# A change to a kernel

A Trainium2 kernel in raw Bass. Each change is traced through the code before it is run; then its result is given, and at the end why.

## The inputs

The reference program's inputs, by name, type and shape:

~~~text
x: float32 [16, 224, 512]
ctx_1024: float32 [16, 750, 512]
L0_attn_wq: float32 [512, 512]
L0_attn_aq: float32 [16, 512]
L0_attn_bq: float32 [512, 16]
L0_attn_wk: float32 [512, 512]
L0_attn_ak: float32 [16, 512]
L0_attn_bk: float32 [512, 16]
L0_attn_wv: float32 [512, 512]
L0_attn_av: float32 [16, 512]
L0_attn_bv: float32 [512, 16]
L0_attn_wo: float32 [512, 512]
L0_attn_ao: float32 [16, 512]
L0_attn_bo: float32 [512, 16]
L0_xattn_sa_wq: float32 [512, 512]
L0_xattn_sa_bq: float32 [512]
L0_xattn_sa_wk: float32 [512, 512]
L0_xattn_sa_bk: float32 [512]
L0_xattn_sa_wv: float32 [512, 512]
L0_xattn_sa_bv: float32 [512]
L0_xattn_ln1_g: float32 [512]
L0_xattn_ln1_b: float32 [512]
L0_xattn_ca_wq: float32 [512, 512]
L0_xattn_ca_bq: float32 [512]
L0_xattn_ca_wk: float32 [512, 512]
L0_xattn_ca_bk: float32 [512]
L0_xattn_ca_wv: float32 [512, 512]
L0_xattn_ca_bv: float32 [512]
L0_xattn_ln2_g: float32 [512]
L0_xattn_ln2_b: float32 [512]
L0_xattn_fc1_w: float32 [512, 2048]
L0_xattn_fc1_b: float32 [2048]
L0_xattn_fc2_w: float32 [2048, 512]
L0_xattn_fc2_b: float32 [512]
L0_xattn_ln3_g: float32 [512]
L0_xattn_ln3_b: float32 [512]
L0_ffn_w1: float32 [2048, 512]
L0_ffn_b1: float32 [2048]
L0_ffn_w2: float32 [512, 2048]
L0_ffn_b2: float32 [512]
~~~

## The kernel

This version passes the check below. Parts that the changes do not touch are left out, as marked.

~~~python
from contextlib import ExitStack
import math
import concourse.bass as bass
from concourse import mybir
ALU = mybir.AluOpType
ACT = mybir.ActivationFunctionType
AX = mybir.AxisListType
F32 = mybir.dt.float32
F16 = mybir.dt.float16
BF16 = mybir.dt.bfloat16
P = 128
D = 512
DC = D // P
T = 224
HD = 32
GH = P // HD
G = D // P
TILES = (0, T - P)
S_ACT = 16.0
S_W = 256.0
UNSPLIT = 1.0 / (S_ACT * S_W)
RESPLIT = S_ACT * UNSPLIT
S_QK = S_ACT * S_ACT
ROOT = math.sqrt(HD)
EXP_SCALE = 1.0 / (S_QK * ROOT)
LIFT = math.log(4096.0) * ROOT
MASK_LHS, MASK_RHS = 1024.0, -60000.0
EPS = 1e-5
MAGIC = 1.5 * 2.0 ** 23
VW = 2 * HD + 1
ST_RING = 3
FF = 2048
class Semaphores(ExitStack):
    def __init__(self):
        super().__init__()
        self.handles = []
    def enter_context(self, context):
        self.handles.append(super().enter_context(context))
        return self.handles[-1]
class Batch:
    def __init__(self, first, i=None, turns=1):
        self.first, self.i, self.turns = first, i, turns
        self.par = first % 2
    def __add__(self, n):
        return Batch(self.first + n, self.i, self.turns)
    def exists(self, total):
        return self.i is not None or 0 <= self.first < total
    def val(self, f):
        v = f(self.first)
        if self.i is None:
            return v
        step = f(self.first + 2) - v
        assert all(f(self.first + 2 * t) == v + step * t for t in range(self.turns)) and v >= 0, (v, step)
        return self.i * step + v if step else v
    def number(self):
        return self.first if self.i is None else self.i * 2 + self.first
def wait(eng, sem, value):
    if not isinstance(value, int) or value > 0:
        eng.wait_ge(sem, value)
def wait_apart(eng, sem, value, passed):
    wait(eng, sem, value)
    if not isinstance(value, int):
        eng.sem_inc(passed, 1)
# ... lines 64 to 76 left out
class WeightSplit:
    def __init__(self, nc, sems, st, tag, pieces, loras, ring, ps=None):
        def sem(name):
            return sems.enter_context(nc.semaphore(f"{tag}_{name}"))
        self.pieces, self.loras, self.ring, self.ps = pieces, loras, ring, ps
        self.w_loaded = [sem(f"w_loaded{n}") for n in range(ring)]
        self.ab_loaded, self.w_hi_done, self.w_lo_done = sem("ab_loaded"), sem("w_hi_done"), sem("w_lo_done")
        self.lora_full, self.merged = sem("lora_full"), sem("merged")
        self.n_lora = sum(x is not None for x in loras)
        self.stage = st.enter_context(nc.sbuf_tensor(f"{tag}_stage", [P, ring, 4, 512], F32))
        if self.n_lora:
            self.ab = st.enter_context(nc.sbuf_tensor(f"{tag}_ab", [16, self.n_lora, 2, 512], F32))
    def sync(self, sp):
        for n, lora in enumerate(self.loras):
            if lora is not None:
                for k in range(2):
                    sp.dma_start(self.ab[:, n, k, :], lora[k]).then_inc(self.ab_loaded, 16)
        for n, (src, _, _) in enumerate(self.pieces):
            if n >= self.ring:
                sp.wait_ge(self.w_lo_done, n - self.ring + 1)
            sp.dma_start(self.stage[:, n % self.ring], src).then_inc(self.w_loaded[n % self.ring], 16)
    def tensor(self, pe):
        for n in range(self.n_lora):
            if n == 0:
                pe.wait_ge(self.ab_loaded, 32 * self.n_lora)
            else:
                pe.wait_ge(self.merged, n)
            for c in range(4):
                last = pe.matmul(self.ps[:, c, :], self.ab[:, n, 0, c * P:(c + 1) * P], self.ab[:, n, 1, :],
                                 start=True, stop=True)
            last.then_inc(self.lora_full, 1)
        pe.wait_ge(self.w_lo_done, len(self.pieces))
    def scalar(self, act):
        for n, (_, hi, _) in enumerate(self.pieces):
            if self.loras[n] is not None:
                act.wait_ge(self.merged, n + 1)
            else:
                act.wait_ge(self.w_loaded[n % self.ring], 16 * (n // self.ring + 1))
            act.mul(hi, self.stage[:, n % self.ring], S_W).then_inc(self.w_hi_done, 1)
    def vector(self, dve):
        for n, (_, hi, lo) in enumerate(self.pieces):
            stage = self.stage[:, n % self.ring]
            dve.wait_ge(self.w_loaded[n % self.ring], 16 * (n // self.ring + 1))
            if self.loras[n] is not None:
                dve.wait_ge(self.lora_full, n + 1)
                dve.scalar_tensor_tensor(stage, self.ps[:, :, :], 1.0 / 16, stage,
                                         ALU.mult, ALU.add).then_inc(self.merged, 1)
                dve.wait_ge(self.merged, n + 1)
            dve.wait_ge(self.w_hi_done, n + 1)
            dve.scalar_tensor_tensor(lo, stage, S_W, hi, ALU.mult, ALU.subtract).then_inc(self.w_lo_done, 1)
def attention(nc, sems, tag, x_in, kv_in, x_out, w, loras, biases, norm, causal, full_slots):
    NB = x_in.shape[0]
    cross = kv_in is not None
    has_wo = len(w) == 4
    KT = kv_in.shape[1] if cross else T
    NCH = 6 if cross else 2
    KC = KT // NCH
    QTILES = (2 if cross else 1) * GH
    PAIRS = NCH // 2 * GH
    HALF = PAIRS // 2
    split_slots = [s for s in range(2) if s not in full_slots]
    N_SPLIT, N_FULL = len(split_slots), len(full_slots)
    O_WIDTH = [HD + 1 if s in full_slots else VW for s in range(2)]
    O_AT = [0, O_WIDTH[0]]
    OW = sum(O_WIDTH)
    st = ExitStack()
    def sb(name, shape, dt):
        return st.enter_context(nc.sbuf_tensor(f"{tag}_{name}", shape, dt))
    def sem(name):
        return sems.enter_context(nc.semaphore(f"{tag}_{name}"))
    with st:
        w_hi = sb("w_hi", [P, DC, 512 * len(w)], F16)
        w_lo = sb("w_lo", [P, DC, 512 * len(w)], F16)
        ps_all = st.enter_context(nc.psum_tensor(f"{tag}_ps", [P, 8, 512], F32))
# ... lines 151 to 166 left out
        vf = sb("vf", [KC, G, NCH, 2 * N_FULL, HD + 1], F32) if N_FULL else None
# ... lines 168 to 198 left out
        spill = nc.dram_tensor(f"{tag}_spill", [2, P, 2 * T + 2 * KT], F16).ap()
# ... lines 200 to 205 left out
        proj_full, proj_hi, proj_free = sem("proj_full"), sem("proj_hi"), sem("proj_free")
# ... lines 207 to 217 left out
        IN_JOBS = ({0: ["x0", "x1"], 1: ["c0", "c1"], 2: ["c2", "c3"], 3: ["c4", "c5"]} if cross
                   else {2: ["x0", "x1"]})
        UNIT_JOBS = ["q", "k0", "k1", "v0", "v1"] if cross else ["qk", "v0"]
        HALVED = ["k0", "k1", "v0"] if cross else []
        LAST_K = "k1" if cross else "qk"
        STACK_DMAS = 5
        LAST_V = "v1" if cross else "v0"
        OUT_JOBS = {1: ["ot0", "ot1"], 2: ["y0", "y1"]} if has_wo else {}
        UNSPLIT_JOBS = ["y0", "y1", "row"]
        ALL_JOBS = [k for d in (IN_JOBS, OUT_JOBS) for ks_ in d.values() for k in ks_] + UNIT_JOBS + ["row"]
        AHEAD = 2 if cross else 1
        NORM_STEP = 3 if has_wo else 1
        STORE_STEP = 1 if has_wo else 3
        def prologue():
            def inputs(b):
                for g in sorted(IN_JOBS):
                    for kind in IN_JOBS[g]:
                        yield kind, Batch(b), 0, 0
            def loads(b):
                yield "load", Batch(b), 0, 0
                for n in range(3 if cross else 0):
                    yield "load c", Batch(b), 0, n
# ... lines 240 to 243 left out
            def unit(g):
                for kind in UNIT_JOBS:
                    if kind in HALVED:
                        yield kind, Batch(0), g, "first half"
                    yield kind, Batch(0), g, 0
                yield "spill", Batch(0), g, 0
                yield "stack", Batch(0), g, 0
# ... lines 251 to 327 left out
        def epilogue():
            yield "evacuate", Batch(NB - 1), G - 1, 1
            for g in sorted(OUT_JOBS):
                for kind in OUT_JOBS[g]:
                    yield kind, Batch(NB - 1), 0, 0
            if has_wo:
                yield "store", Batch(NB - 2), 0, 0
            yield "norm", Batch(NB - 1), 0, 0
            yield "apply", Batch(NB - 1), 0, 0
            yield "store", Batch(NB - 1), 0, 0
# ... lines 338 to 343 left out
        for kind, b, g, n in whole:
# ... lines 345 to 348 left out
        def run(eng, perform):
            for event in prologue():
                perform(*event)
            def body(b):
                for g in range(G):
                    for event in step(b, g):
                        perform(*event)
            over_batches(eng, NB, body)
            for event in epilogue():
                perform(*event)
        def job_no(kind, b, g):
            return b.val(lambda k: job_index[kind, k, g]), job_index[kind, b.first, g] % 2
        def no(b, g, per_unit, n):
            return b.val(lambda k: (G * k + g) * per_unit + n)
        def slot(n):
            return n % HALF % 2
        def head(n):
            return n // HALF + 2 * slot(n)
        def chunk(n):
            return n % HALF // 2 * 2
        def p_buffer(n):
            return n % 4 if N_SPLIT != 1 else n % 4 // 2
        def split_no(g, n):
            return (g * PAIRS + n) // (2 // N_SPLIT) + 1
        def probabilities_ready(b, g, n):
            if slot(n) in full_slots:
                return exp_done, no(b, g, PAIRS, n + 1)
            return lo_done, b.val(lambda k: G * k * PAIRS * N_SPLIT // 2 + split_no(g, n))
        def st_bank(g, n):
            m = g * PAIRS + n
            return 1 if not cross and m == G * PAIRS - 1 else m % ST_RING
        def st_free(b, g, n):
            m = g * PAIRS + n
            back = next(d for d in range(1, G * PAIRS) if st_bank(0, (m - d) % (G * PAIRS)) == st_bank(g, n))
            if m < back and b.i is None and b.first == 0:
                return exp_done, 0
            past = m - back
            return probabilities_ready(b + (past // (G * PAIRS)), past // PAIRS % G, past % PAIRS)
        def done_before(b, g, per_unit, n, ring):
            return b.val(lambda k: max((G * k + g) * per_unit + n - ring + 1, 0))
        def inputs_split(k):
            return job_index[kv_name, k, 0] if cross or k < 2 else job_index[LAST_V, k - 1, 3]
        def stack_count(b, g, own):
            return b.val(lambda k: 16 * STACK_DMAS * ((G * k + g) // 2 + own))
        def destination(kind, b, g, part):
# ... lines 394 to 414 left out
            return vs[:, g, c0:c1, :, cols] if N_SPLIT else None, KC, (c1 - c0) * P, dict(c=c1 - c0, h=GH)
        def slot_heads(values, slots):
            return values[:, :, 2 * slots[0]:2 * slots[-1] + 2, :]
        def source(kind, b, g, bank):
            _, parts, n, dims = destination(kind, b, g, 0)
            ps = ps_proj[0:parts, bank, 0:n]
            if dims is None:
                return ps
            if "h" in dims:
                return ps.rearrange("p (c h t) -> p c h t", **dims)
            return ps.rearrange("p (c t) -> p c t", **dims)
        def job_scale(kind):
            return S_ACT if kind[0] in "xco" else RESPLIT
        block = st.enter_context(nc.Block())
        @block.sync
        def _(sp):
            if biases is not None:
                sp.dma_start(b_row[:, :], biases[:, 0:2 * D]).then_inc(bias_in, 16)
            def perform(kind, b, g, part):
# ... lines 434 to 454 left out
                elif kind == "residual":
                    if has_wo:
                        wait_apart(sp, proj_free, b.val(lambda k: job_index["y1", k - 2, 0] + 1 if k >= 2 else 0),
                                   passed)
                    else:
# ... lines 460 to 463 left out
                elif kind == "spill":
                    wait_apart(sp, proj_free, b.val(lambda k: job_index[LAST_K, k, g] + 1), passed)
                    wait(sp, stacked[g % 2], stack_count(b, g, 0))
                    sp.dma_start(spill[g % 2], proj[:, g % 2, :]).then_inc(spilled[g % 2], 16)
                elif kind == "stack":
                    sp.wait_ge(spilled[g % 2], b.val(lambda k: 16 * ((G * k + g) // 2 + 1)))
                    heads = spill[g % 2].rearrange("(h d) n -> d h n", d=HD)
                    sp.dma_start(qk_stack[0:HD, g], heads[:, :, T:2 * T + KT]).then_inc(stacked[g % 2], 16)
                    for r, q_at in ((HD, T), (2 * HD, 0)):
                        sp.dma_start(qs[r:r + HD, g], heads[:, :, q_at:q_at + T]).then_inc(stacked[g % 2], 16)
                        sp.dma_start(ks[r:r + HD, g], heads[:, :, 2 * T + KT:]).then_inc(stacked[g % 2], 16)
                elif kind == "row":
                    wait(sp, proj_free, b.val(lambda k: job_index[kind, k, g] + 1))
                    sp.dma_start(qs[96:97, g, :, :], mrow[:, g % 2, :]).then_inc(mrow_in[g % 2], 16)
                elif kind == "store":
# ... lines 479 to 487 left out
        def _(pe):
            pe.wait_ge(const_pool, 1)
            pe.wait_ge(const_dve, 1)
            def transposes(bank, n, tiles):
                for rows, chunks, at in tiles:
                    for c in range(chunks):
                        k = rows.shape[0]
                        last = pe.transpose(ps_proj[:, bank, c * n + at:c * n + at + k],
                                            rows[:, c * P:(c + 1) * P], ident[0:k, 0:k])
                return last
            def split_product(out, left, right, first=True, halves=(0, 1)):
                for c in range(DC):
                    if c // (DC // 2) in halves:
                        for n, (i, j) in enumerate(((0, 0), (0, 1), (1, 0))):
                            mm = pe.matmul(out, left(i, c), right(j, c), start=first and c == 0 and n == 0,
                                           stop=c == DC - 1 and n == 2)
                return mm
            def perform(kind, b, g, n):
# ... lines 506 to 510 left out
                elif kind in ALL_JOBS:
                    job, bank = job_no(kind, b, g)
                    halves = (0, 1) if kind not in HALVED else (0,) if n == "first half" else (1,)
                    if 0 in halves:
                        wait(pe, proj_free, b.val(lambda k: max(job_index[kind, k, g] - 1, 0)))
                    w_part = (w_hi, w_lo)
                    if kind in ("x0", "x1"):
# ... lines 518 to 535 left out
                    elif kind in ("y0", "y1"):
                        pe.wait_ge(proj_free, b.val(lambda k: job_index["ot1", k, 0] + 1))
                        q0 = TILES[int(kind[1])]
                        last = split_product(ps_proj[:, bank, :], lambda i, c: ot[:, i, c, q0:q0 + P],
                                             lambda j, c: w_part[j][:, c, 3 * D:4 * D])
                    else:
                        pe.wait_ge(proj_free, b.val(lambda k: inputs_split(k) + 1))
                        if kind[0] == "v":
                            c0, c1 = (0, min(4, NCH)) if kind == "v0" else (4, NCH)
# ... lines 545 to 567 left out
                elif kind == "max":
# ... lines 569 to 577 left out
                    else:
                        wait(pe, max_done, done_before(b, g, QTILES, n, 2))
                        for t in range(2):
# ... lines 581 to 585 left out
                            last = pe.matmul(ps_qk[:, n % 2, t * T + k0:t * T + k1],
                                             qs[0:96, g, n, TILES[t]:TILES[t] + P], ks[0:96, g, n, k0:k1],
                                             start=not first, stop=not causal or first)
                            if causal and not first:
                                last = pe.matmul(ps_qk[:, n % 2, t * T + TILES[t]:t * T + T], mask_eye[:, :],
                                                 mask_q[:, t, TILES[t]:T], start=False, stop=True)
                    last.then_inc(qk_full, 1)
                elif kind == "scores":
# ... lines 594 to 596 left out
                    bank = st_bank(g, n)
                    h, c0 = head(n), chunk(n)
                    for c in (c0, c0 + 1):
                        first = causal and c > 0
                        q0, at = (c * KC if causal else 0), (c - c0) * T
                        if first:
                            pe.matmul(ps_st[0:KC, bank, at:at + T], mask_eye[0:KC, 0:KC], mask_k[:, c, :],
                                      start=True, stop=False)
                        last = pe.matmul(ps_st[0:KC, bank, at + q0:at + T], ks[:, g, h, c * KC:(c + 1) * KC],
                                         qs[:, g, h, q0:T], start=not first, stop=not causal or first)
                        if causal and not first:
                            last = pe.matmul(ps_st[0:KC, bank, at:at + KC], mask_eye[0:KC, 0:KC],
                                             mask_k[:, c, 0:KC], start=False, stop=True)
                    last.then_inc(st_full, 1)
                elif kind == "values":
                    if n % HALF == 0:
                        wait(pe, pv_evac, no(b, g, 2, n // HALF))
                    if n == 0:
                        pe.wait_ge(proj_free, b.val(lambda k: job_index[LAST_V, k, g] + 1))
                    pe.wait_ge(*probabilities_ready(b, g, n))
                    s, c0, buf = slot(n), chunk(n), p_buffer(n)
                    for c in (c0, c0 + 1):
                        for t, q0 in enumerate(TILES):
                            at = (c - c0) * T + q0
                            first = n % HALF == 0 and c == 0 and t == 0
                            final = n % HALF == HALF - 1 and c == NCH - 1 and t == 1
                            if s in full_slots:
                                last = pe.matmul(ps_pv[:, t, O_AT[s]:O_AT[s] + HD + 1], p_full[:, buf, at:at + P],
                                                 vf[:, g, c, 2 * full_slots.index(s) + n // HALF, :],
                                                 start=first, stop=final)
                                continue
                            both = [(p_hi[:, buf, at:at + P], VW), (p_lo[:, buf, at:at + P], HD + 1)]
                            for k, (left, cols) in enumerate(both if c == 0 else both[::-1]):
                                last = pe.matmul(ps_pv[:, t, O_AT[s]:O_AT[s] + cols], left,
                                                 vs[:, g, c, 2 * split_slots.index(s) + n // HALF, 0:cols],
                                                 start=first and k == 0, stop=final and k == 1)
                    last.then_inc(pv_done, 1)
            run(pe, perform)
        @block.scalar
        def _(act):
            act.wait_ge(const_dve, 1)
            def perform(kind, b, g, n):
                if n == "first half":
                    return
                if kind == "weights":
                    weights.scalar(act)
                elif kind in ALL_JOBS and kind not in UNSPLIT_JOBS:
                    job, bank = job_no(kind, b, g)
                    if kind in ("q", "qk"):
                        wait(act, spilled[g % 2], b.val(lambda k: 16 * ((G * k + g) // 2)))
                    act.wait_ge(proj_full, b.val(lambda k: job_index[kind, k, g] + 1))
                    out, src = destination(kind, b, g, 0)[0], source(kind, b, g, bank)
                    if kind[0] == "v":
                        if N_FULL:
                            c0, c1 = (0, min(4, NCH)) if kind == "v0" else (4, NCH)
                            last = act.mul(vf[:, g, c0:c1, :, 0:HD], slot_heads(src, full_slots), RESPLIT)
                        if N_SPLIT:
                            last = act.mul(out, slot_heads(src, split_slots), RESPLIT)
                        last.then_inc(proj_hi, 1)
                    else:
                        act.mul(out, src, job_scale(kind)).then_inc(proj_hi, 1)
                elif kind == "scores":
                    act.wait_ge(st_full, no(b, g, PAIRS, n + 1))
                    wait(act, pv_done, done_before(b, g, PAIRS, n, 4))
                    scores = ps_st[0:KC, st_bank(g, n), 0:2 * T]
                    if slot(n) in full_slots:
                        act.activation(p_full[:, p_buffer(n), :], scores, ACT.Exp, scale=EXP_SCALE
                                       ).then_inc(exp_done, 1)
                    else:
                        act.activation(p_hi[:, p_buffer(n), :], scores, ACT.Exp, scale=EXP_SCALE)
                        act.activation(scores, scores, ACT.Exp, scale=EXP_SCALE).then_inc(exp_done, 1)
                elif kind == "evacuate":
                    act.wait_ge(pv_done, no(b, g, PAIRS, HALF * (n + 1)))
                    if n == 0:
                        wait(act, o_done, done_before(b, g, 1, 0, 2))
                        wait(act, rden_done, done_before(b, g, 1, 0, 2))
                    act.copy(o_raw[:, g % 2, :, OW * n:OW * (n + 1)], ps_pv).then_inc(pv_evac, 1)
            run(act, perform)
        @block.vector
        def _(dve):
            if N_SPLIT:
                dve.memset(vs[:, :, :, :, HD:HD + 1], S_ACT)
            if N_FULL:
                dve.memset(vf[:, :, :, :, HD:HD + 1], S_ACT)
            dve.memset(ks[96:97, :, :, :], S_QK).then_inc(const_dve, 1)
            if biases is not None:
                dve.wait_ge(bias_in, 16)
                dve.tensor_scalar(b_pair[0:1, :], b_row[:, :], S_W, None, ALU.mult).then_inc(b_split, 1)
                dve.wait_ge(b_split, 1)
                dve.scalar_tensor_tensor(b_lo[:, :], b_row[:, :], S_W, b_pair[0:1, :], ALU.mult,
                                         ALU.subtract).then_inc(b_split, 1)
                dve.memset(ones[:, :], S_ACT).then_inc(b_split, 1)
            def perform(kind, b, g, n):
                if n == "first half":
                    return
                if kind == "weights":
                    weights.vector(dve)
                elif kind in ALL_JOBS:
                    job, bank = job_no(kind, b, g)
                    if kind[0] == "y":
                        t = int(kind[1])
                        dve.wait_ge(proj_full, b.val(lambda k: job_index[kind, k, g] + 1))
                        if t == 0:
                            wait(dve, yn_done, b.val(lambda k: 2 * k))
                            dve.wait_ge(x_res_in[b.par], b.val(lambda k: 32 * (k // 2 + 1)))
                        last = dve.scalar_tensor_tensor(z[:, t, :], ps_proj[:, bank, :], UNSPLIT,
                                                        x_res[:, b.par, t, :], ALU.mult, ALU.add)
                        last.then_inc(proj_free, 1)
                    elif kind == "row":
                        dve.wait_ge(proj_full, b.val(lambda k: job_index[kind, k, g] + 1))
                        wait(dve, mrow_in[g % 2], b.val(lambda k: 16 * ((G * k + g) // 2)))
                        dve.tensor_scalar(mrow[:, g % 2, :], ps_proj[0:GH, bank, 0:T], -1.0 / S_QK, LIFT,
                                          ALU.mult, ALU.add).then_inc(proj_free, 1)
                    elif kind[0] == "v" and not N_SPLIT:
                        dve.wait_ge(proj_hi, b.val(lambda k: hi_index[kind, k, g] + 1))
                        dve.sem_inc(proj_free, 1)
                    else:
                        dve.wait_ge(proj_hi, b.val(lambda k: hi_index[kind, k, g] + 1))
                        src = source(kind, b, g, bank)
                        if kind[0] == "v":
                            src = slot_heads(src, split_slots)
                        dve.scalar_tensor_tensor(destination(kind, b, g, 1)[0], src,
                                                 job_scale(kind), destination(kind, b, g, 0)[0],
                                                 ALU.mult, ALU.subtract).then_inc(proj_free, 1)
                elif kind == "max":
                    dve.wait_ge(qk_full, no(b, g, QTILES, n + 1))
                    if cross:
                        h, t = n // 2, n % 2
                        dve.tensor_reduce(mx[:, g, t, h:h + 1], ps_qk[:, :, 0:KT // 2], AX.XY, ALU.max
                                          ).then_inc(max_done, 1)
                    else:
                        dve.tensor_reduce(mx[:, g, :, n], ps_qk[:, n % 2, 0:2 * T].rearrange("p (t k) -> p t k", t=2),
                                          AX.X, ALU.max).then_inc(max_done, 1)
                elif kind == "scores" and slot(n) in split_slots:
                    dve.wait_ge(exp_done, no(b, g, PAIRS, n + 1))
                    buf = p_buffer(n)
                    dve.tensor_tensor(p_lo[:, buf, :], ps_st[0:KC, st_bank(g, n), 0:2 * T], p_hi[:, buf, :],
                                      ALU.subtract).then_inc(lo_done, 1)
                elif kind == "evacuate" and n == 1:
                    dve.wait_ge(pv_evac, no(b, g, 2, 2))
                    wait(dve, o_done, done_before(b, g, 1, 0, 2))
                    halves = o_raw[:, g % 2, :, :].rearrange("p t (j v) -> p t j v", j=2)
                    for s in range(2):
                        last = dve.reciprocal(rden[:, g % 2, s, :, :].unsqueeze(3),
                                              halves[:, :, :, O_AT[s] + HD:O_AT[s] + HD + 1])
                    last.then_inc(rden_done, 1)
                elif kind == "norm":
                    if has_wo:
                        dve.wait_ge(proj_free, b.val(lambda k: job_index["y1", k, 0] + 1))
                    else:
                        dve.wait_ge(z_done, b.val(lambda k: k + 1))
# ... lines 748 to 753 left out
                elif kind == "apply":
# ... lines 755 to 759 left out
                    for t in range(2):
                        dve.tensor_scalar((y if norm is None else yn)[:, t, :], z[:, t, :], mv[:, t, 0:1],
                                          rstd[:, t:t + 1], ALU.subtract, ALU.mult).then_inc(yn_done, 1)
            run(dve, perform)
        @block.gpsimd
        def _(pool):
            pool.memset(neghalf[:, :], -0.5)
            if causal:
                pool.memset(mask_q[:, :, :], 0.0)
                pool.memset(mask_k[:, :, :], 0.0)
                pool.memset(mask_eye[:, :], 0.0)
            pool.memset(ident[:, :], 0.0).then_inc(masks_clear, 1)
            pool.wait_ge(masks_clear, 1)
            if causal:
                for t, q0 in enumerate(TILES):
                    pool.affine_select(out=mask_q[:, t, :], in_=mask_q[:, t, :], compare_op=ALU.is_ge,
                                       fill=MASK_RHS, base=q0, pattern=[[-1, T]], channel_multiplier=1)
                for c in range(NCH):
                    pool.affine_select(out=mask_k[:, c, :], in_=mask_k[:, c, :], compare_op=ALU.is_ge,
                                       fill=MASK_RHS, base=-c * KC, pattern=[[1, T]], channel_multiplier=-1)
# ... lines 780 to 788 left out
            def perform(kind, b, g, n):
                if kind == "evacuate" and n == 1:
# ... lines 791 to 793 left out
                    for s in split_slots:
                        at = O_AT[s]
                        pool.tensor_tensor(o_sum[:, split_slots.index(s), :, :, :], halves[:, :, :, at:at + HD],
                                           halves[:, :, :, at + HD + 1:at + VW], ALU.add).then_inc(osum_done, 1)
                    wait(pool, osum_done, no(b, g, N_SPLIT, N_SPLIT))
                    pool.wait_ge(rden_done, no(b, g, 1, 1))
# ... lines 800 to 839 left out
class BiasSplit:
    def __init__(self, nc, sems, st, tag, biases):
        self.biases = biases
        self.row_in, self.hi_done, self.lo_done, self.lo_placed = (
            sems.enter_context(nc.semaphore(f"{tag}_{n}")) for n in ("row_in", "row_hi", "row_lo", "row_placed"))
        self.rows = [st.enter_context(nc.sbuf_tensor(f"{tag}_row{n}", [1, pair.shape[1]], F32))
                     for n, (_, pair) in enumerate(biases)]
        self.lows = [st.enter_context(nc.sbuf_tensor(f"{tag}_low{n}", [1, pair.shape[1]], F16))
                     for n, (_, pair) in enumerate(biases)]
    def sync(self, sp):
        for row, (src, _) in zip(self.rows, self.biases):
            sp.dma_start(row[:, :], src).then_inc(self.row_in, 16)
    def placed(self, sp):
        sp.wait_ge(self.lo_done, len(self.biases))
        for low, (_, pair) in zip(self.lows, self.biases):
            sp.dma_start(pair[1:2, :], low[:, :]).then_inc(self.lo_placed, 16)
        sp.wait_ge(self.lo_placed, 16 * len(self.biases))
    def vector(self, dve):
        dve.wait_ge(self.row_in, 16 * len(self.biases))
        for row, (_, pair) in zip(self.rows, self.biases):
            dve.tensor_scalar(pair[0:1, :], row[:, :], S_W, None, ALU.mult).then_inc(self.hi_done, 1)
        dve.wait_ge(self.hi_done, len(self.biases))
        for row, low, (_, pair) in zip(self.rows, self.lows, self.biases):
            dve.scalar_tensor_tensor(low[:, :], row[:, :], S_W, pair[0:1, :], ALU.mult, ALU.subtract
                                     ).then_inc(self.lo_done, 1)
class TernaryWeights:
    STEPS = 4
    def __init__(self, nc, sems, st, tag, mats, w_mean):
        def sem(name):
            return sems.enter_context(nc.semaphore(f"{tag}_{name}"))
# ... lines 870 to 873 left out
        self.stages = [st.enter_context(nc.sbuf_tensor(f"{tag}_stage{n}", [P, DC * FF], F32))
                       for n in range(len(mats))]
        self.sums = st.enter_context(nc.sbuf_tensor(f"{tag}_sums", [P, len(mats)], F32))
        self.inverse = st.enter_context(nc.sbuf_tensor(f"{tag}_inverse", [P, len(mats)], F32))
        self.ones = st.enter_context(nc.sbuf_tensor(f"{tag}_ones", [P, P], F32))
        self.ps = st.enter_context(nc.psum_tensor(f"{tag}_ps", [P, 512], F32))
    def sync(self, sp):
        for n, (src, _) in enumerate(self.mats):
            sp.dma_start(self.stages[n][:, :].rearrange("p (c n) -> p c n", c=src.shape[1]), src
                         ).then_inc(self.w_in[n], 16)
    def tensor(self, pe):
        pe.wait_ge(self.ones_set, 1)
        for n in range(len(self.mats)):
            pe.wait_ge(self.sums_done, n + 1)
            if n:
                pe.wait_ge(self.step, self.STEPS * (n - 1) + 1)
            pe.matmul(self.ps[:, 0:1], self.ones[:, :], self.sums[:, n:n + 1], start=True, stop=True
                      ).then_inc(self.total_full, 1)
    def scalar(self, act):
        for n, (_, out) in enumerate(self.mats):
            act.wait_ge(self.w_in[n], 16)
            act.activation(out, self.stages[n][:, :], ACT.Abs, accum_out=self.sums[:, n:n + 1]
                           ).then_inc(self.sums_done, 1)
# ... lines 897 to 899 left out
            def link(instruction, k):
                instruction.then_inc(self.step, 1)
                dve.wait_ge(self.step, self.STEPS * n + k)
# ... lines 903 to 909 left out
def feed_forward(nc, sems, tag, x_in, x_skip, x_out, fc1, fc1_b, fc2, fc2_b, norm, bit1, bit1_b, bit2, bit2_b):
    T, TILES = 2 * P, (0, P)
    x_in, x_skip, x_out = (a.rearrange("b t d -> (b t) d").rearrange("(n t) d -> n t d", t=T)
                           for a in (x_in, x_skip, x_out))
    NB = x_in.shape[0]
    FC = FF // P
    FB = FF // 512
    st = ExitStack()
    def sb(name, shape, dt):
        return st.enter_context(nc.sbuf_tensor(f"{tag}_{name}", shape, dt))
    def sem(name):
        return sems.enter_context(nc.semaphore(f"{tag}_{name}"))
    with st:
# ... lines 923 to 934 left out
        with ExitStack() as stages:
# ... lines 936 to 940 left out
            b1_in = stages.enter_context(nc.sbuf_tensor(f"{tag}_b1_in", [P, FC], F32))
# ... lines 942 to 944 left out
            def _(sp):
                sp.dma_start(b1_in[:, :], fc1_b).then_inc(b1_loaded, 16)
                bias_split.sync(sp)
                ternary.sync(sp)
                split.sync(sp)
                bias_split.placed(sp)
            @block.tensor
            def _(pe):
                ternary.tensor(pe)
            @block.scalar
            def _(act):
                ternary.scalar(act)
                split.scalar(act)
            @block.vector
            def _(dve):
                dve.wait_ge(b1_loaded, 16)
                dve.tensor_scalar(b1_cols[:, :], b1_in[:, :], S_ACT, None, ALU.mult)
                bias_split.vector(dve)
                ternary.vector(dve)
                split.vector(dve)
# ... lines 965 to 988 left out
        ps_f = st.enter_context(nc.psum_tensor(f"{tag}_ps_f", [P, 2, 512], F32))
        ps_c = st.enter_context(nc.psum_tensor(f"{tag}_ps_c", [P, 2, 512], F32))
        ps_g = st.enter_context(nc.psum_tensor(f"{tag}_ps_g", [P, 2, 512], F32))
        ps_d = st.enter_context(nc.psum_tensor(f"{tag}_ps_d", [P, 2, 512], F32))
# ... lines 993 to 1003 left out
        F_JOBS = ["x0", "x1"] + [f"f{n}" for n in range(FC // 2)]
        G_JOBS = ["xq"] + [f"g{n}" for n in range(2 * FB)] + [f"h{n}" for n in range(FC // 4)]
        NF, NG = len(F_JOBS), len(G_JOBS)
        C0_PARTS = [f"c0 part {n}" for n in range(2 * FB)]
        def step(b):
            def is_(n):
                return (b + n).exists(NB)
# ... lines 1011 to 1053 left out
        def run(eng, perform):
            def body(b):
                for event in step(b):
                    perform(*event)
            over_batches(eng, NB, body)
            body(Batch(NB))
            body(Batch(NB + 1))
        def nth(b, per_batch, n):
            return b.val(lambda k: per_batch * k + n)
        def ring(b, per_batch, n):
            return b.val(lambda k: max(per_batch * k + n - 1, 0))
        def f_bank(b, kind):
            return (NF * b.par + F_JOBS.index(kind)) % 2
        def g_bank(b, kind):
            return (NG * b.par + G_JOBS.index(kind)) % 2
        X_DVE, X_POOL, X_ACT = 15, 7, 2
        H_DVE, H_POOL = 10, 1
        Y_DVE, Y_POOL = 3, 3
        block = st.enter_context(nc.Block())
        @block.sync
        def _(sp):
            def perform(kind, b):
# ... lines 1076 to 1080 left out
                elif kind == "skip":
                    if b.i is None and b.first == 0:
                        for dst, src in ((gain, norm[0]), (shift, norm[1]), (bb1, bit1_b), (bb2, bit2_b)):
                            sp.dma_start(dst[:, :], src.partition_broadcast(P)).then_inc(vectors_in, 16)
                    wait_apart(sp, x_pool, b.val(lambda k: max(X_POOL * (k - 1) + 4, 0)), passed)
                    for t, q0 in enumerate(TILES):
# ... lines 1087 to 1205 left out
        def _(dve):
            dve.memset(ones[:, :], S_ACT).then_inc(const_dve, 1)
            def link(instruction, chain, b, per_batch, n):
                instruction.then_inc(chain, 1)
                wait_apart(dve, chain, nth(b, per_batch, n), passed)
            def row_stats(rows, which, chain, b, per_batch, n):
                for t in range(2):
                    last = dve.bn_stats(stats[:, which, t, :], rows[:, t, :])
                link(last, chain, b, per_batch, n)
                for t in range(2):
                    last = dve.bn_aggr(mv[:, which, t, :], stats[:, which, t, :])
                last.then_inc(chain, 1)
            def normalize(out, rows, which):
                for t in range(2):
                    last = dve.tensor_scalar(out[:, t, :], rows[:, t, :], mv[:, which, t, 0:1],
                                             rstd[:, which, t:t + 1], ALU.subtract, ALU.mult)
                return last
            def scales(which, chain, b, per_batch, n, pool_chain, pool_count, columns):
                src = square_sum[:, which, :, 0:columns]
                link(dve.tensor_reduce(ms[:, which, :], src, AX.X, ALU.add), chain, b, per_batch, n)
                dve.tensor_scalar(ms[:, which, :], ms[:, which, :], 1.0 / (D if which == 0 else FF), EPS,
                                  ALU.mult, ALU.add).then_inc(chain, 1)
                dve.wait_ge(pool_chain, pool_count)
                link(dve.tensor_tensor(clipped[:, which, :], peak[:, which, :], rms[:, which, :], ALU.mult),
# ... lines 1230 to 1237 left out
            def perform(kind, b):
# ... lines 1239 to 1245 left out
                elif kind in ("c0", "c1"):
# ... lines 1247 to 1251 left out
                    dve.scalar_tensor_tensor(z[:, t, :], ps_c[:, t, :], UNSPLIT, x_rows[:, b.par, t, :],
                                             ALU.mult, ALU.add).then_inc(z_done, 1)
                elif kind == "norm3":
                    if b.i is None and b.first == 0:
# ... lines 1256 to 1286 left out
                elif kind in G_JOBS:
# ... lines 1288 to 1290 left out
                    dve.scalar_tensor_tensor(hg[:, n // FB, cols], ps_g[:, bank, :], to_real[:, 0, n // FB:n // FB + 1],
                                             bb1[:, cols], ALU.mult, ALU.add).then_inc(g_free, 1)
                elif kind[0:4] == "gelu":
                    n = int(kind[4])
# ... lines 1295 to 1311 left out
                elif kind in ("d0", "d1"):
# ... lines 1313 to 1316 left out
                    dve.scalar_tensor_tensor(z2[:, t, :], ps_d[:, t, :], to_real[:, 1, t:t + 1], x5[:, t, :],
                                             ALU.mult, ALU.add).then_inc(z2_done, 1)
                elif kind == "last":
                    dve.wait_ge(y_pool, nth(b, Y_POOL, 1))
# ... lines 1321 to 1327 left out
        def _(pool):
# ... lines 1329 to 1337 left out
            def link(instruction, chain, b, per_batch, n):
                instruction.then_inc(chain, 1)
                wait_apart(pool, chain, nth(b, per_batch, n), passed)
            def root(which, chain, b, per_batch, n):
                link(pool.tensor_scalar(ve[:, which, :], mv[:, which, :, 1], EPS, None, ALU.add), chain, b, per_batch, n)
                pool.tensor_tensor(rstd[:, which, :], ve[:, which, :], neghalf[:, :], ALU.pow).then_inc(chain, 1)
            def rows_of(vector):
                return vector[:, :].unsqueeze(1).to_broadcast([P, 2, D])
            def perform(kind, b):
# ... lines 1347 to 1351 left out
                    wait_apart(pool, x_dve, nth(b, X_DVE, 2), passed)
                    root(0, x_pool, b, X_POOL, 1)
                elif kind == "apply3":
                    wait_apart(pool, x_dve, nth(b, X_DVE, 3), passed)
                    link(pool.tensor_tensor(z[:, :, :], z[:, :, :], rows_of(gain), ALU.mult), x_pool, b, X_POOL, 3)
                    pool.wait_ge(skip_done, nth(b, 1, 1))
                    pool.tensor_tensor(z[:, :, :], z[:, :, :], skip_rows[:, :, :], ALU.add).then_inc(x_pool, 1)
                elif kind == "norm5":
                    wait_apart(pool, x_dve, nth(b, X_DVE, 5), passed)
                    root(1, x_pool, b, X_POOL, 5)
                elif kind == "x_scale":
                    wait_apart(pool, x_dve, nth(b, X_DVE, 9), passed)
                    pool.tensor_tensor(rms[:, 0, :], ms[:, 0, :], neghalf[:, :], ALU.pow).then_inc(x_pool, 1)
                elif kind == "h_scale":
                    wait_apart(pool, h_dve, nth(b, H_DVE, 4), passed)
                    pool.tensor_tensor(rms[:, 1, :], ms[:, 1, :], neghalf[:, :], ALU.pow).then_inc(h_pool, 1)
                elif kind == "d1":
                    wait_apart(pool, z2_done, nth(b, 2, 2), passed)
                    link(pool.tensor_tensor(z2[:, :, :], z2[:, :, :], rows_of(bb2), ALU.add), y_pool, b, Y_POOL, 1)
                elif kind == "last":
                    wait_apart(pool, y_dve, nth(b, Y_DVE, 2), passed)
                    root(2, y_pool, b, Y_POOL, 2)
            run(pool, perform)
def decoder_layer(nc, x, ctx, attn, loras, sa, sa_bias, ln1, ca, ca_bias, ln2, fc1, fc1_b, fc2, fc2_b, ln3,
                  bit1, bit1_b, bit2, bit2_b, out):
    x1, x2, x3 = (nc.dram_tensor(n, list(x.shape), F32).ap() for n in ("x1", "x2", "x3"))
    phases = [
        lambda sems: attention(nc, sems, "causal", x, None, x1, attn, loras, None, None, True, (0,)),
        lambda sems: attention(nc, sems, "self", x1, None, x2, sa, [None] * 3, sa_bias, ln1, False, (0,)),
        lambda sems: attention(nc, sems, "cross", x2, ctx, x3, ca, [None] * 3, ca_bias, ln2, False, (0,)),
        lambda sems: feed_forward(nc, sems, "ffn", x3, x1, out, fc1, fc1_b, fc2, fc2_b, ln3,
                                  bit1, bit1_b, bit2, bit2_b)]
    for n, phase in enumerate(phases):
        with Semaphores() as sems:
            phase(sems)
            if n + 1 < len(phases):
                with nc.Block() as block:
                    @block.sync
                    def _(sp):
                        for handle in sems.handles:
                            sp.sem_clear(handle)
def kernel(**inputs):
    import numpy as np
    import concourse.bacc as bacc
    from concourse.bass_utils import run_bass_kernel_spmd
    nc = bacc.Bacc("TRN2", target_bir_lowering=False, num_devices=1)
    arrays = {}
    def give(name, a):
        a = np.ascontiguousarray(a)
        arrays[name] = a
        return nc.dram_tensor(name, a.shape, mybir.dt.from_np(a.dtype), kind="ExternalInput").ap()
    def row(prefix, *names):
        return give(prefix + "_row", np.concatenate([inputs[n] for n in names]).reshape(1, -1))
    x, ctx = give("x", inputs["x"]), give("ctx", inputs["ctx_1024"])
    attn = [give("attn_w" + n, inputs["L0_attn_w" + n].T) for n in "qkvo"]
    loras = [(give("attn_a" + n, inputs["L0_attn_a" + n]), give("attn_b" + n, inputs["L0_attn_b" + n].T))
             for n in "qkvo"]
    sa = [give("sa_w" + n, inputs["L0_xattn_sa_w" + n]) for n in "qkv"]
    ca = [give("ca_w" + n, inputs["L0_xattn_ca_w" + n]) for n in "qkv"]
    sa_bias = row("sa_b", *["L0_xattn_sa_b" + n for n in "qkv"])
    ca_bias = row("ca_b", *["L0_xattn_ca_b" + n for n in "qkv"])
    ln1, ln2, ln3 = ((row(f"ln{k}_g", f"L0_xattn_ln{k}_g"), row(f"ln{k}_b", f"L0_xattn_ln{k}_b")) for k in (1, 2, 3))
    fc1, fc2 = give("fc1", inputs["L0_xattn_fc1_w"]), give("fc2", inputs["L0_xattn_fc2_w"])
    fc1_b = give("fc1_b_columns", np.asarray(inputs["L0_xattn_fc1_b"]).reshape(-1, P).T)
# ... lines 1416 to 1418 left out
    out = nc.dram_tensor("out", inputs["x"].shape, F32, kind="ExternalOutput").ap()
    decoder_layer(nc, x, ctx, attn, loras, sa, sa_bias, ln1, ca, ca_bias, ln2, fc1, fc1_b, fc2, fc2_b, ln3,
                  bit1, bit1_b, bit2, bit2_b, out)
    result = run_bass_kernel_spmd(nc, [arrays], core_ids=[0])
    return result.results[0]["out"]
~~~

## The check

Each version is built for the chip and then run in the instruction-level simulator with its race detector on. The run must end, and the outputs must be finite and agree with the reference within bounds. A version can fail by a data race, a semaphore race, a deadlock, NaN or inf, wrong values, a read of memory that it has not written, or a refusal by the build. The simulator fills memory that was never written with NaN and refuses most reads of bytes that still belong to an earlier tile.

## Change 1, to the kernel above

~~~diff
--- before.py
+++ after.py
@@ -649,7 +649,7 @@
                     if kind[0] == "v":
                         if N_FULL:
                             c0, c1 = (0, min(4, NCH)) if kind == "v0" else (4, NCH)
-                            last = act.mul(vf[:, g, c0:c1, :, 0:HD], slot_heads(src, full_slots), RESPLIT)
+                            last = act.mul(vf[:, g, c0:c1, 0:2, 0:HD], slot_heads(src, full_slots[0:1]), RESPLIT)
                         if N_SPLIT:
                             last = act.mul(out, slot_heads(src, split_slots), RESPLIT)
                         last.then_inc(proj_hi, 1)
@@ -709,7 +709,10 @@
                                           ALU.mult, ALU.add).then_inc(proj_free, 1)
                     elif kind[0] == "v" and not N_SPLIT:
                         dve.wait_ge(proj_hi, b.val(lambda k: hi_index[kind, k, g] + 1))
-                        dve.sem_inc(proj_free, 1)
+                        c0, c1 = (0, min(4, NCH)) if kind == "v0" else (4, NCH)
+                        dve.tensor_scalar(vf[:, g, c0:c1, 2:4, 0:HD],
+                                          slot_heads(source(kind, b, g, bank), full_slots[1:2]), RESPLIT, None,
+                                          ALU.mult).then_inc(proj_free, 1)
                     else:
                         dve.wait_ge(proj_hi, b.val(lambda k: hi_index[kind, k, g] + 1))
                         src = source(kind, b, g, bank)
@@ -1376,9 +1379,9 @@
                   bit1, bit1_b, bit2, bit2_b, out):
     x1, x2, x3 = (nc.dram_tensor(n, list(x.shape), F32).ap() for n in ("x1", "x2", "x3"))
     phases = [
-        lambda sems: attention(nc, sems, "causal", x, None, x1, attn, loras, None, None, True, (0,)),
-        lambda sems: attention(nc, sems, "self", x1, None, x2, sa, [None] * 3, sa_bias, ln1, False, (0,)),
-        lambda sems: attention(nc, sems, "cross", x2, ctx, x3, ca, [None] * 3, ca_bias, ln2, False, (0,)),
+        lambda sems: attention(nc, sems, "causal", x, None, x1, attn, loras, None, None, True, ()),
+        lambda sems: attention(nc, sems, "self", x1, None, x2, sa, [None] * 3, sa_bias, ln1, False, ()),
+        lambda sems: attention(nc, sems, "cross", x2, ctx, x3, ca, [None] * 3, ca_bias, ln2, False, (0, 1)),
         lambda sems: feed_forward(nc, sems, "ffn", x3, x1, out, fc1, fc1_b, fc2, fc2_b, ln3,
                                   bit1, bit1_b, bit2, bit2_b)]
     for n, phase in enumerate(phases):
~~~

### Trace

1. The diff, in order.
 - Scalar block, "v" jobs, `N_FULL` branch: `act.mul` now writes `vf[:, g, c0:c1, 0:2, 0:HD]` from the heads of `full_slots[0:1]` only.
 - Vector block, "v" jobs with `not N_SPLIT`: `dve.sem_inc(proj_free, 1)` becomes a `dve.tensor_scalar` that reads the same projection bank, writes `vf[:, g, c0:c1, 2:4, 0:HD]` and increments `proj_free`.
 - `decoder_layer`: causal and self go from `(0,)` to `()`, cross goes to `(0, 1)`. This moves `N_SPLIT`, `N_FULL`, `O_WIDTH`, `O_AT`, `OW`, `p_buffer`, `split_no`, and which of `vs`, `vf`, `p_hi`, `p_lo`, `p_full` are used.

2. Derived constants.
 - Causal and self: `split_slots = [0, 1]`, `N_SPLIT = 2`, `N_FULL = 0`, `O_WIDTH = [65, 65]`, `O_AT = [0, 65]`, `OW = 130`, `PAIRS = 4`, `HALF = 2`.
 - Cross: `N_SPLIT = 0`, `N_FULL = 2`, `O_WIDTH = [33, 33]`, `OW = 66`, `PAIRS = 12`, `HALF = 6`.
 - Two t rows of 130 fp32 are 1040 bytes, which fits one 2 KiB bank. The definition of `ps_pv` is left out.

3. Hunk 1: do the shapes and heads match? Only cross reaches it, since `N_FULL` is 0 elsewhere. `source` gives `[KC, c, 4, 32]`. `slot_heads(src, (0,))` takes heads 0:2, so source and output are both `[KC, c, 2, 32]`. With `head(n) = n // HALF + 2 * slot(n)`, slot 0 owns heads 0 and 1. The values matmul reads `2 * full_slots.index(s) + n // HALF`, which is 0 or 1 for slot 0. For "v0" c is 0:4 and for "v1" 4:6. They agree.

4. Hunk 2: shape and legality. `full_slots[1:2]` is `(1,)`, so the slice is 2:4; output `[KC, c, 2, 32]` matches. `vf` is allocated `2 * N_FULL = 4` wide, so 2:4 is inside. The values matmul for slot 1 reads indices 2 and 3, heads 2 and 3. VectorE may read one tensor from PSUM, and the output is fp32 in SBUF. The form `tensor_scalar(out, in, const, None, ALU.mult)` already appears for `b_pair`. The scale `RESPLIT` equals the scalar side's.

5. Does the new read meet ACT or PE in the same PSUM bank? The Trainium skill's PSUM page says that two engines in one bank and quadrant at once raise a collision, reads included. ACT reads the bank in `act.mul(...)` and `last.then_inc(proj_hi, 1)` fires on its completion; there is now one instruction in that group, so it is the one carrying the increment. DVE waits `proj_hi >= hi_index + 1` first. PE rewrites the bank after `proj_free >= job_index - 1`, which counts the job two back as freed; that increment now rides the DVE instruction itself. The bank is handed PE, ACT, DVE, PE without overlap.

6. Are both halves of `vf` in place before PE reads them? PE at `n == 0` waits `proj_free >= job_index[LAST_V] + 1`, with `LAST_V = "v1"`. Reaching that count needs the DVE write for v1, and DVE had waited for ACT's write. v0 comes earlier on both. The column `HD` comes from `dve.memset(vf[:, :, :, :, HD:HD + 1], S_ACT)`, ahead of the `ks` memset that raises `const_dve`, which PE waits for.

7. Can the DVE write overtake the previous batch's readers of `vf[:, g]`? The v job's matmuls for batch k+1 raise `proj_full`; ACT waits for that and DVE waits for ACT. Matmuls complete in program order, and the event order puts the values of batch k unit g before the next batch's v job for that unit, as the existing ACT write to `vf` already needs. The lines of `step` are left out. The new write stands strictly later than the ACT write, so it gets the same protection through `proj_hi`.

8. `N_SPLIT = 0`: does any division by zero run? `split_no` has `2 // N_SPLIT`, but `probabilities_ready` returns `exp_done` first when `slot(n) in full_slots`, always true in cross. `destination` returns `vs[...] if N_SPLIT else None`, and `out` is used only under `if N_SPLIT`. The final `else` of the DVE job branch, which calls `slot_heads(src, split_slots)` for v, is shadowed by the `not N_SPLIT` branch. In the pool, the loop over `split_slots` is empty and `wait(pool, osum_done, no(b, g, 0, 0))` evaluates to 0, so no wait is emitted; `val` has step 0 and returns the integer. Pool then waits `rden_done`, and DVE raised that after `pv_evac` reached 2 per unit, so `o_raw` is complete. The allocations of `o_sum`, `vs`, `p_hi`, `p_lo` are left out.

9. Cross probabilities by hand. Pairs 0, 1, 2, 3 use `p_buffer` 0, 1, 2, 3; pair 4 takes buffer 0 and ACT waits `pv_done` through `done_before(b, g, PAIRS, n, 4)`, count n - 3 = 1, which is pair 0 done. Pair 11 uses buffer 3 after count 8, pair 7 done. PE's values wait `exp_done >= n + 1`. Score banks wait `exp_done` of the last user; only ACT reads them now, so that suffices. `p_full` needs four buffers; its line is left out.

10. Causal and self probabilities. `split_no(g, n) = (g * 4 + n) // 1 + 1`: unit 0 gives 1, 2, 3, 4, and unit 3 pair 3 gives 16. The batch base is `G * k * PAIRS * 2 // 2 = 16k`. DVE raises `lo_done` once for each pair in both slots, so counts match. Buffers `n % 4` are 0 to 3, reused under the same distance-4 `pv_done` wait. DVE writes `p_lo` after `exp_done`, hence after ACT's wait. Every pair now follows the chain that slot 1 followed.

11. Does this close a cycle? For a score bank PE now waits `lo_done` of an earlier pair; DVE raises it in that pair's "scores" event, needing only `exp_done`, which needs that pair's `st_full` and the `pv_done` of the pair four back. Every such dependency points backwards in the event list. For m = 15 bank 1 was last used by 13; for m = 1 of the next batch, by 15. The fallback `return exp_done, 0` is skipped by `wait` at 0.

12. PSUM accumulation in `ps_pv`. Split slot 0 opens with `start` at c = 0, t = 0, k = 0 over columns 0:65; the bank's bits clear, and t = 1 and slot 1 overwrite on first touch. At c = 0 the VW-wide product comes first, so `p_lo` adds to 33 columns already written. In cross, slot 0 opens over 33 columns, and slot 1 at column 33 overwrites on clear bits. `final` falls on odd n = `HALF - 1`, slot 1, as before.

13. Evacuation. `act.copy` moves `OW` columns at `OW * n`; `halves` splits by j = 2. The reciprocal reads column 32 and `O_AT[1] + 32`: 97 of 130, or 65 of 66, both sums. The pool loop adds 32 columns at `at` to those at `at + 33` for both slots, raising `osum_done` twice per unit, and waits `no(b, g, 2, 2)`.

14. Space. Cross: `vf` grows 6336 bytes; `vs` of about 6240 goes. Causal and self lose `vf`; wider `o_raw` and `o_sum` add roughly 2 KiB if sized by these constants. Growth is small and the total cannot be formed.

15. Accuracy. The split product drops only lo times lo, as slot 1 already did; cross becomes full fp32 in both slots.

16. Weighing. No fault was met. The riskiest new access is the DVE read of the projection bank with its write to `vf[..., 2:4, :]`, closed by `dve.wait_ge(proj_hi, ...)` and the `proj_free` increment on that instruction. The residual risk is in the left-out allocations for `N_SPLIT = 0` and `N_FULL = 0`, which the printed branches appear to foresee. The forecast is a pass.

Verdict before the run: it passes the check (chance of passing: 84 in 100).

### Result

The version passed the check. It also gave the right result on a Trainium2 chip.

## Why change 1 passed

A near version failed with a semaphore race:

~~~text
SemaphoreRace: DVE (I-21647) increments semaphore 231:cross_proj_free from 11 to 12 and is not ordered after SP (I-12636)'s wait for it >= 11, which can be met by DVE (I-21645) (incremented it to 11) and also by this update: on hardware the wait may pass after either.
~~~

From that version to this one:

~~~diff
--- before.py
+++ after.py
@@ -650,5 +650,5 @@
                         if N_FULL:
                             c0, c1 = (0, min(4, NCH)) if kind == "v0" else (4, NCH)
-                            last = act.mul(vf[:, g, c0:c1, :, 0:HD], slot_heads(src, full_slots), RESPLIT)
+                            last = act.mul(vf[:, g, c0:c1, 0:2, 0:HD], slot_heads(src, full_slots[0:1]), RESPLIT)
                         if N_SPLIT:
                             last = act.mul(out, slot_heads(src, split_slots), RESPLIT)
@@ -710,5 +710,8 @@
                     elif kind[0] == "v" and not N_SPLIT:
                         dve.wait_ge(proj_hi, b.val(lambda k: hi_index[kind, k, g] + 1))
-                        dve.sem_inc(proj_free, 1)
+                        c0, c1 = (0, min(4, NCH)) if kind == "v0" else (4, NCH)
+                        dve.tensor_scalar(vf[:, g, c0:c1, 2:4, 0:HD],
+                                          slot_heads(source(kind, b, g, bank), full_slots[1:2]), RESPLIT, None,
+                                          ALU.mult).then_inc(proj_free, 1)
                     else:
                         dve.wait_ge(proj_hi, b.val(lambda k: hi_index[kind, k, g] + 1))
~~~

The easiest place to break is the `proj_free` count in the cross phase. There `full_slots` is `(0, 1)`, so `N_SPLIT` is 0 and every "v" job takes the `not N_SPLIT` branch.

In the near version that branch ended in `dve.sem_inc(proj_free, 1)`. The Trainium skill's PSUM page puts semaphore operations on the sequencer, which waits only for earlier instructions to be dispatched, not completed. The wait on `proj_hi` in front follows ACT's work. It does not show that the preceding DVE subtraction has finished. The bare increment can therefore land before that instruction's own.

The message shows this: I-21647 raises `cross_proj_free` from 11 to 12, and SP's wait for 11 can be met by I-21645 or by it. Likely the wait is the "spill" one, `job_index[LAST_K, k, g] + 1`. Two x, six c, q, k0 and k1 make 11 jobs, so I-21645 is likely k1's subtraction and I-21647 v0's `sem_inc`. SP could then spill `proj` before k1's low half lands.

In this version the increment is `.then_inc(proj_free, 1)` on a `tensor_scalar`. Engine-attached updates fire on completion, and VectorE's queue is strict FIFO, so 12 follows 11. The instruction also does real work, filling `vf[:, g, c0:c1, 2:4, 0:HD]`, while ACT fills `0:2`.

The trace in hindsight. Step 5 decided it, noting that "that increment now rides the DVE instruction itself". But it used this only for reuse of the PSUM bank. No step saw that the replaced `sem_inc` could overtake the k1 increment and release SP's spill early, so the main risk was closed only in part. Steps 2, 7, 9 and 14 leaned on left-out lines: `ps_pv`, the event order in `step`, the size of `p_full`, and the allocations. The pass settles for this run that the build has room, that the `N_SPLIT = 0` and `N_FULL = 0` paths build and run, and that values stay within bounds. The stated chip run gave the right result too.

To carry over. When a branch raises a shared completion count with a bare `sem_inc` behind engine instructions that raise the same count, check whether a waiter on the earlier value can be released before the earlier instruction completes.
